# A change to a kernel

A Trainium2 kernel in raw Bass. Each change is traced through the code before it is run; then its result is given, and at the end why.

## The inputs

The reference program's inputs, by name, type and shape:

~~~text
x: float32 [50000, 160]
src: int32 [25000]
dst: int32 [25000]
edge_attr_10: float32 [25000, 10]
edge_attr_16: float32 [25000, 16]
edge_attr_4: float32 [25000, 4]
edge_attr_8: float32 [25000, 8]
node_vec1: float32 [50000, 1]
node_vec1_n2: float32 [50000, 1]
node_vec1_n3: float32 [50000, 1]
L0_gnn_W_sc_s: float32 [64, 64]
L0_gnn_W_sc_v: float32 [32, 32]
L0_gnn_W1_s: float32 [64, 64]
L0_gnn_W1_v: float32 [32, 32]
L0_gnn_W2_s: float32 [96, 64]
L0_gnn_W2_v: float32 [96, 32]
L0_gnn_W3: float32 [96, 1]
L0_gnn_fcW1: float32 [8, 64]
L0_gnn_fcW2: float32 [64, 192]
L1_gnn_W_si0: float32 [64, 64]
L1_gnn_W_si1: float32 [32, 32]
L1_gnn_W_l1_0: float32 [64, 64]
L1_gnn_W_l1_1: float32 [32, 32]
L1_gnn_W_l2_00: float32 [64, 64]
L1_gnn_W_l2_10: float32 [32, 64]
L1_gnn_W_l2_01: float32 [64, 32]
L1_gnn_W_l2_11: float32 [32, 32]
L1_gnn_W_fc1: float32 [10, 100]
L1_gnn_W_fc2: float32 [100, 192]
L2_gnn_Wfc1: float32 [16, 64]
L2_gnn_Wfc2: float32 [64, 192]
L2_gnn_Wsc0: float32 [64, 64]
L2_gnn_Wsc1: float32 [32, 32]
L2_gnn_Wl1_0: float32 [64, 64]
L2_gnn_Wl1_1: float32 [32, 32]
L2_gnn_Wl2_s: float32 [96, 64]
L2_gnn_Wl2_v: float32 [96, 32]
L2_gnn_Wa: float32 [96, 1]
L3_gnn_Ws_sc_a: float32 [64, 64]
L3_gnn_Wv_sc_a: float32 [32, 32]
L3_gnn_Ws_sc_c: float32 [64, 64]
L3_gnn_Wv_sc_c: float32 [32, 32]
L3_gnn_Ws_l1_a: float32 [64, 64]
L3_gnn_Wv_l1_a: float32 [32, 32]
L3_gnn_Ws_l1_c: float32 [64, 64]
L3_gnn_Wv_l1_c: float32 [32, 32]
L3_gnn_W_fc1: float32 [10, 100]
L3_gnn_W_fc2: float32 [100, 192]
L3_gnn_Ws_l2_a: float32 [96, 96]
L3_gnn_Wv_l2_a: float32 [96, 96]
L3_gnn_Ws_l2_c: float32 [96, 96]
L3_gnn_Wv_l2_c: float32 [96, 96]
L3_gnn_Ws_l3: float32 [96, 64]
L3_gnn_Wv_l3: float32 [96, 32]
~~~

## The kernel

This version passes the check below. Parts that the changes do not touch are left out, as marked.

~~~python
import numpy as np
import concourse.bass as bass
from concourse import mybir
from contextlib import ExitStack
N_NODES, N_EDGES = 50000, 25000
S, V = 64, 32
F = S + 3 * V
XW = F + 4
P = 128
BT = 4
NBLK = 100
NP = NBLK * BT * P
NPAIR = 98
NT = 2 * NPAIR
EP = NT * P
EA = 38
RING = 4
AW = 2 + F
AW3 = 2 * F
# ... lines 20 to 23 left out
C_S, C_X = float(np.sin(np.pi / 8.0)), float(np.cos(np.pi / 8.0))
EPS = 1e-5
# ... lines 26 to 31 stand in the diff
    dict(rad=8, at=4, hid=64, silu=True, hs=r(8), w=r(64), fs=r(64), fv=r(32), sc=r(64), scv=r(32),
         conv=r(10) * r(96), extra=0.1 * r(10) * r(96), groups=1),
    dict(rad=10, at=12, hid=100, silu=False, hs=r(10), w=float(np.sqrt(2.0)) * r(100), fs=r(64), fv=r(32),
         sc=r(64), scv=r(32), conv=0.5 * 0.25 * r(96), extra=1.0, groups=1),
# ... lines 36 to 48 left out
def back(k, turn, lag):
    return (k - lag) % RING, turn + (k - lag) // RING
def steps(eng, first, last, steady, body):
    lo, hi = steady
    for q in range(first, lo):
        body(q, q % RING, q // RING)
    with eng.Fori(0, (hi - lo) // RING) as i:
        for k in range(RING):
            body(i * RING + (lo + k), k, i + lo // RING)
    for q in range(hi, last):
        body(q, q % RING, q // RING)
def within(q, lo, hi):
    return lo <= q < hi if isinstance(q, int) else True
def wait(eng, sem, value):
    if isinstance(value, int) and value <= 0:
        return
    eng.wait_ge(sem, value)
def alone(eng, passed):
    eng.sem_inc(passed, 1)
def build(nc, nodes, pairs, eattr, w, out):
    f32, i32 = mybir.dt.float32, mybir.dt.int32
    ALU, ACT, AX = mybir.AluOpType, mybir.ActivationFunctionType, mybir.AxisListType
    ctx = ExitStack()
    with ctx:
        def sb(name, shape, dt=f32):
            return ctx.enter_context(nc.sbuf_tensor(name, shape, dt))
        def sem(name):
            return ctx.enter_context(nc.semaphore(name))
# ... lines 77 to 80 left out
        agg3 = nc.dram_tensor("aggregates_3", (NP, AW3), f32, kind="Internal").ap()
# ... lines 82 to 85 left out
        same_all = sb("same_all", [P, EP])
        meta_all = sb("meta_all", [P, NPAIR, 16])
# ... lines 88 to 101 stand in the diff
        sidx = sb("sidx", [P, RING, 2])
        xg = sb("xg", [P, RING, 2, XC])
        xT = sb("xT", [P, 2, 512])
# ... lines 105 to 107 left out
        msg = sb("msg", [P, 2, 2, 4, MR])
        dprod = sb("dprod", [P, 2, 3, 32])
# ... lines 110 to 129 stand in the diff
        pairs0 = part(0, 512).bitcast(i32)
        prev0 = part(512, 512).bitcast(i32)
# ... lines 132 to 151 left out
        sort_pair = arena[:, 7020:7022].bitcast(i32)
        sort_attr = arena[:, 7024:7024 + EA]
# ... lines 154 to 160 stand in the diff
        dcol_turned = sem("dcol_turned")
        copied, sort_dma, pos_ready, sort_io, sort_chain = (sem("copied"), sem("sort_dma"), sem("pos_ready"),
                                                            sem("sort_io"), sem("sort_chain"))
        ranks_free = sem("ranks_free")
        bcast_in, scattered, iota_ready = sem("bcast_in"), sem("scattered"), sem("iota_ready")
        records_ready = sem("records_ready")
        stage_zero, rows_in, attr_in0, stage_in = sem("stage_zero"), sem("rows_in"), sem("attr_in0"), sem("stage_in")
# ... lines 168 to 174 left out
        zeroed, zeroed3 = sem("zeroed"), sem("zeroed3")
        meta_in, ea_in, sidx_in = sems("meta_in", RING), sems("ea_in", RING), sems("sidx_in", RING)
        gathered, spread = sems("gathered", RING), sems("spread", RING)
        turned, turned_out = sem("turned"), sem("turned_out")
        h_ready, h_act, f_ready, w_ready = sem("h_ready"), sem("h_act"), sem("f_ready"), sem("w_ready")
        y_ready, wy_ready, dprod_ready, msg_ready = sem("y_ready"), sem("wy_ready"), sem("dprod_ready"), sem("msg_ready")
        fa_out, f_summed = sem("fa_out"), sem("f_summed")
# ... lines 182 to 194 stand in the diff
        EDGE_STEADY, POOL_STEADY = (4, 96), (8, 96)
        NODE_STEADY = (4, NBLK)
# ... lines 197 to 200 left out
        def node_count(l, b):
            return b + (l * NBLK + 1)
        def node_slot(l, turn):
            return turn + (l * (NBLK // RING) + 1)
        block = ctx.enter_context(nc.Block())
        N_ROWS_IN, N_STAGE = 5, 0
        def weight_loads():
            g = lambda n: w[n]
            loads = []
            for l, L in enumerate(LAYERS):
                names = [
# ... lines 212 to 220 left out
                    dict(fc1='L3_gnn_W_fc1', fc2='L3_gnn_W_fc2', s=['L3_gnn_Ws_l1_a', 'L3_gnn_Ws_l1_c'],
                         v=['L3_gnn_Wv_l1_a', 'L3_gnn_Wv_l1_c'], cs=['L3_gnn_Ws_sc_a', 'L3_gnn_Ws_sc_c'],
                         cv=['L3_gnn_Wv_sc_a', 'L3_gnn_Wv_sc_c'], l2s=None, l2v=None, ex=None),
                ][l]
                st = STAGE[l]
                loads.append((fc1[l][100:100 + L["rad"], :], g(names['fc1'])))
# ... lines 227 to 241 stand in the diff
                        row += g(n).shape[0]
                    row = 1
# ... lines 244 to 258 left out
            return loads
        STAGE, col = [], 0
# ... lines 261 to 267 stand in the diff
            STAGE.append(st)
        assert col <= 4096
        LOADS = weight_loads()
        flat = lambda ap: ap.rearrange("e c -> (e c)")
# ... lines 272 to 275 left out
        def _(sp):
# ... lines 277 to 302 left out
            for l in range(4):
                L = LAYERS[l]
                def edge_loads(q, k, turn):
                    if within(q, 0, NPAIR):
                        pair = (NPAIR - 1) - q
                        if not isinstance(q, int):
                            pair = sp.snap(pair)
                        ea = rec_attr.rearrange("(q t p) c -> p q t c", t=2, p=P)
                        wait(sp, msg_ready, edge_count(l, q - RING))
                        alone(sp, passed["sp"])
                        sp.dma_start(meta[:, k, :], meta_all[:, bass.ds(pair, 1), :]
                                     .rearrange("p o c -> p (o c)")).then_inc(meta_in[k], 16)
                        sp.dma_start(xg[:, k, :, XW:XW + L["rad"]],
                                     ea[:, bass.ds(pair, 1), :, L["at"]:L["at"] + L["rad"]]
                                     .rearrange("p o t c -> p (o t) c")).then_inc(ea_in[k], 16)
                    if within(q, 4, NPAIR + 4):
                        pair = (NPAIR + 3) - q
                        if not isinstance(q, int):
                            pair = sp.snap(pair)
                        if l or within(q, 8, NPAIR + 8):
                            kk, tt = back(k, turn, 8)
                            wait(sp, spread[kk], slot_count(l, kk, tt) * 32)
                            alone(sp, passed["sp"])
                        sp.dma_start(sidx[:, k, :], meta_all[:, bass.ds(pair, 1), 2:4]
# ... lines 327 to 337 stand in the diff
                for k in range(RING):
                    sp.wait_ge(spread[k], 32 * slot_uses[k] * (l + 1))
# ... lines 340 to 346 stand in the diff
                    sp.dma_start(abuf[:, k].rearrange("p t c -> p (t c)"),
                                 arows[bass.ds(b, 1)].rearrange("o p c -> (o p) c")).then_inc(a_in[k], 16)
# ... lines 349 to 356 stand in the diff
            gp.wait_ge(ident_a, 1)
            gp.affine_select(out=ident[:, :], in_=ident[:, :], compare_op=ALU.not_equal, fill=1.0, base=0,
                             pattern=[[-1, P]], channel_multiplier=1).then_inc(ident_ready, 1)
            gp.dma_start(rec_pairs.rearrange("(q e) c -> q (e c)", q=P), pairs.rearrange("(q e) c -> q (e c)", q=P)).then_inc(copied, 16)
# ... lines 361 to 385 left out
            for l in range(4):
                def edge_moves(q, k, turn):
# ... lines 388 to 394 left out
                    if within(q, 6, NPAIR + 6):
                        kk, tt = back(k, turn, 6)
                        gp.wait_ge(tot_out, edge_count(l, q - 6))
                        gp.wait_ge(sidx_in[kk], slot_count(l, kk, tt) * 16)
                        alone(gp, passed["gp"])
                        for t in range(2):
                            at = bass.IndirectOffsetOnAxis(ap=sidx[:, kk, t:t + 1].bitcast(i32), axis=0)
                            gp.indirect_dma_start(agg if l < 3 else agg3, at, tot[:, kk, t, 0:aw[l]], None,
                                                  bounds_check=NP - 1, oob_is_err=False).then_inc(spread[kk], 16)
# ... lines 404 to 473 stand in the diff
            pe.wait_ge(viol_ready, 1)
            nc.tensor.matmul(bank[0][0:1, 0:1], viol, ones[0:NPAIR, 0:1], start=True, stop=True).then_inc(viol_summed, 1)
# ... lines 476 to 504 left out
            for l in range(4):
# ... lines 506 to 510 left out
                def edge_products(q, k, turn):
# ... lines 512 to 562 left out
                        second_map(1)
# ... lines 564 to 575 stand in the diff
                            last = nc.tensor.matmul(bank[2][:, t * 192:(t + 1) * 192], hT[0:L["hid"], k2, t * P:(t + 1) * P],
# ... lines 577 to 582 left out
                pe.wait_ge(msg_ready, edge_count(l, NPAIR - 1))
# ... lines 584 to 614 stand in the diff
            act.wait_ge(meta_ready, 1)
            act.wait_ge(weights_ready, 1)
            for l in range(4):
                L = LAYERS[l]
                G = L["groups"]
                fb = [bank[3], bank[3]] if G == 1 else [bank[3], bank[4]]
# ... lines 621 to 668 left out
                def node_copies(b, k, turn):
                    if within(b, 0, NBLK):
                        base = b * 2 + 2 * l * NBLK
# ... lines 672 to 691 stand in the diff
            def link(ins):
                count[0] += 1
                ins.then_inc(chain, 1)
# ... lines 695 to 701 stand in the diff
            nc.vector.tensor_copy(dst0, pairs0.rearrange("q (e c) -> q e c", c=2)[:, :, 1])
# ... lines 703 to 706 left out
            nc.vector.tensor_scalar(flag, bank[0][0:1, 0:1], 0.5, None, ALU.is_gt).then_inc(flag_ready, 1)
# ... lines 708 to 778 left out
            dve.engine_nop().then_inc(meta_ready, 1)
            dve.wait_ge(stage_in, 16 * len(LOADS))
            scaled = lambda to, of, c: nc.vector.tensor_scalar(to, of, float(c), None, ALU.mult)
            for l, L in enumerate(LAYERS):
                st, hid, G = STAGE[l], L["hid"], L["groups"]
                scaled(fc2[l][:, 0:160], stage[0:hid, st['fc2']:st['fc2'] + 160], L["w"])
# ... lines 785 to 795 stand in the diff
                        scaled(w2[l][:, t, 0:1], stage[0:MR, o:o + 1], L["extra"])
# ... lines 797 to 817 left out
            for l in range(4):
                L = LAYERS[l]
                G = L["groups"]
                def edge_vectors(q, k, turn):
# ... lines 822 to 849 left out
                    else:
                        dve.wait_ge(fa_out, q + 1)
                        for t in range(2):
                            last = nc.vector.scalar_tensor_tensor(out=fsum[:, k2, t, :], in0=bank[3 + t][:, F:2 * F],
# ... lines 854 to 866 left out
                    dve.wait_ge(dprod_ready, edge_count(l, q))
# ... lines 868 to 944 stand in the diff
    a = {n: np.asarray(v) for n, v in inputs.items()}
    rows = lambda n, fill=0: np.full((n, 1), fill)
# ... lines 947 to 950 left out
    pairs = np.stack([np.concatenate([a["src"], np.zeros(pad, np.int32)]),
                      np.concatenate([a["dst"], np.full(pad, N_NODES, np.int32)])], axis=1)
# ... lines 953 to 963 left out
~~~

## The check

Each version is built for the chip and then run in the instruction-level simulator with its race detector on. The run must end, and the outputs must be finite and agree with the reference within bounds. A version can fail by a data race, a semaphore race, a deadlock, NaN or inf, wrong values, a read of memory that it has not written, or a refusal by the build. The simulator fills memory that was never written with NaN and refuses most reads of bytes that still belong to an earlier tile.

## Change 1, to the kernel above

~~~diff
--- before.py
+++ after.py
@@ -26,6 +26,7 @@
 SORT_COLS = 784
 TWO_PI_HI = 6.28125
 TWO_PI_LO = float(2 * np.pi - 6.28125)
+GUESS = float(0x5f3759df)
 ROUND = 12582912.0
 r = lambda n: float(1.0 / np.sqrt(float(n)))
 LAYERS = [
@@ -88,14 +89,16 @@
         dst_col = sb("dst_col", [P, NPAIR, 2])
         ident = sb("ident", [P, P])
         ones = sb("ones", [P, 1])
-        eps = sb("eps", [P, 1])
+        half_pi = sb("half_pi", [P, 1])
         zeros = sb("zeros", [P, 2025])
         fc1 = [sb(f"fc1_{l}", [P, L["hid"]]) for l, L in enumerate(LAYERS)]
         fc2 = [sb(f"fc2_{l}", [L["hid"], 192]) for l, L in enumerate(LAYERS)]
         w1s = [sb(f"w1s_{l}", [S, L["groups"] * S]) for l, L in enumerate(LAYERS)]
         w1v = [sb(f"w1v_{l}", [96, L["groups"] * 96]) for l, L in enumerate(LAYERS)]
-        scs = [sb(f"scs_{l}", [S, L["groups"] * S]) for l, L in enumerate(LAYERS)]
-        scv = [sb(f"scv_{l}", [96, L["groups"] * 96]) for l, L in enumerate(LAYERS)]
+        sc_head = [sb(f"sc_head_{l}", [P, F]) for l in range(3)]
+        sc_tail = [sb(f"sc_tail_{l}", [P, 96]) for l in range(3)]
+        scs3 = sb("scs_3", [S, 2 * S])
+        scv3 = sb("scv_3", [96, 2 * 96])
         aw = [AW, AW, AW, AW3]
         w2 = [sb(f"w2_{l}", [MR, 2, aw[l]]) for l in range(4)]
         meta = sb("meta", [P, RING, 16])
@@ -110,20 +113,22 @@
         fsum = sb("fsum", [P, 2, 2, F])
         aggT = sb("aggT", [MR, 2, 512])
         tot = sb("tot", [P, RING, 2, AW3])
-        arena = sb("arena", [P, RING * BT * (XW + AW + F)])
+        arena = sb("arena", [P, RING * BT * (XW + AW + XW)])
         o1 = RING * BT * XW
         o2 = o1 + RING * BT * AW
         xn = arena[:, 0:o1].rearrange("p (r t c) -> p r t c", r=RING, t=BT)
         an = arena[:, o1:o2].rearrange("p (r t c) -> p r t c", r=RING, t=BT)
-        yn = arena[:, o2:o2 + RING * BT * F].rearrange("p (r t c) -> p r t c", r=RING, t=BT)
+        yn = arena[:, o2:o2 + RING * BT * XW].rearrange("p (r t c) -> p r t c", r=RING, t=BT)
         an3 = same_all[:, 0:RING * BT * AW3].rearrange("p (r t c) -> p r t c", r=RING, t=BT)
         stats = sb("stats", [P, 2, BT, 6])
         mv = sb("mv", [P, RING, BT, 2])
-        std = sb("std", [P, RING, BT])
+        var = sb("var", [P, 2, BT])
+        newton = sb("newton", [P, 2, 3, BT])
         rstd = sb("rstd", [P, RING, BT])
         shift = sb("shift", [P, RING, BT])
         gates = sb("gates", [P, RING, BT, 2])
-        trig = sb("trig", [P, RING, 6, 2, BT])
+        trig = sb("trig", [P, RING, 6, BT])
+        waves = sb("waves", [P, RING, 2, BT])
         inv_count = sb("inv_count", [P, RING, 2, BT])
         def part(a, n, rows=NPAIR):
             return arena[0:rows, a:a + n]
@@ -154,7 +159,7 @@
         attr_rows = same_all[0:NPAIR, 4096:4096 + 256 * EA]
         stage = same_all[:, 0:4096]
         bank = [ctx.enter_context(nc.psum_tensor(f"bank{i}", [P, 512], f32)) for i in range(8)]
-        passed = {e: sem(f"passed_{e}") for e in ("sp", "gp", "pe", "dve")}
+        passed = {e: sem(f"passed_{e}") for e in ("sp", "gp", "pe", "dve", "act")}
         filled = sem("filled")
         given_in, given_seen = sem("given_in"), sem("given_seen")
         viol_ready, viol_summed, flag_ready = sem("viol_ready"), sem("viol_summed"), sem("flag_ready")
@@ -182,13 +187,15 @@
         carried_tot = sem("carried_tot")
         summed, summed_out = sems("summed", 2), sems("summed_out", 2)
         tot_ready, carried, tot_out = sems("tot_ready", 2), sems("carried", 2), sem("tot_out")
-        y_half, y_part, count_max = sem("y_half"), sem("y_part"), sem("count_max")
-        TRIG_OPS = 12
+        y_part, count_max = sem("y_part"), sem("count_max")
+        TRIG_OPS = 8
         PC2 = TRIG_OPS * NBLK
+        ROOT_OPS = 11
         x_in, a_in, stored = sems("x_in", RING), sems("a_in", RING), sems("stored", RING)
         nturned, nturned_out, sc_ready = sem("nturned"), sem("nturned_out"), sem("sc_ready")
+        abs_ready, gated, pair_summed, attr_copied = sem("abs_ready"), sem("gated"), sem("pair_summed"), sem("attr_copied")
         y_stt, y_sum, stats_ready, mv_ready = sem("y_stt"), sem("y_sum"), sem("stats_ready"), sem("mv_ready")
-        std_ready, rstd_ready, shift_ready, normed = sem("std_ready"), sem("rstd_ready"), sem("shift_ready"), sem("normed")
+        root_chain, shift_ready, normed = sem("root_chain"), sem("shift_ready"), sem("normed")
         gates_ready, trig_ready, sin_ready, count_ready, pool_chain = (sem("gates_ready"), sem("trig_ready"),
                                                                        sem("sin_ready"), sem("count_ready"), sem("pool_chain"))
         slot_uses = [len(range(k, NPAIR, RING)) for k in range(RING)]
@@ -227,15 +234,23 @@
                 o, f = st['fc2'], g(names['fc2'])
                 for at, a, b in ((0, 0, 64), (64, 128, 160), (96, 64, 128), (160, 160, 192)):
                     loads.append((stage[0:L["hid"], o + at:o + at + b - a], f[:, a:b]))
-                for key, name in (('w1s', 's'), ('scs', 'cs')):
+                for key, name in (('w1s', 's'), ('scs', 'cs'))[0:1 if l < 3 else 2]:
                     for j, n in enumerate(names[name]):
                         loads.append((stage[0:S, st[key] + j * S:st[key] + (j + 1) * S], g(n)))
-                for key, name in (('w1v', 'v'), ('scv', 'cv')):
+                for key, name in (('w1v', 'v'), ('scv', 'cv'))[0:1 if l < 3 else 2]:
                     for j, n in enumerate(names[name]):
                         for d in range(3):
                             c = st[key] + j * 96 + d * V
                             loads.append((stage[d:d + 3 * (V - 1) + 1:3, c:c + V], g(n)))
                 if l < 3:
+                    loads.append((stage[0:S, st['head']:st['head'] + S], g(names['cs'][0])))
+                    for d in range(3):
+                        of = g(names['cv'][0])
+                        cut = -(-(64 - d) // 3)
+                        c, row = st['head'] + S + d * V, S + d
+                        loads.append((stage[row:row + 3 * (cut - 1) + 1:3, c:c + V], of[0:cut, :]))
+                        c, row = st['tail'] + d * V, 96 + 3 * cut + d - 64
+                        loads.append((stage[row:row + 3 * (V - cut - 1) + 1:3, c:c + V], of[cut:V, :]))
                     o, row = st['w2'], 1
                     for n in names['l2s']:
                         loads.append((stage[row:row + g(n).shape[0], o + 2:o + 2 + S], g(n)))
@@ -261,7 +276,8 @@
         for l, L in enumerate(LAYERS):
             st = {}
             for key, width in (('fc2', 192), ('w1s', L["groups"] * S), ('w1v', L["groups"] * 96),
-                               ('scs', L["groups"] * S), ('scv', L["groups"] * 96),
+                               ('scs' if l == 3 else 'head', 2 * S if l == 3 else F),
+                               ('scv' if l == 3 else 'tail', 2 * 96 if l == 3 else 96),
                                ('w2', AW) if l < 3 else ('l2', 480 + 4 * MR)):
                 st[key] = col
                 col += width
@@ -327,11 +343,13 @@
                                      .rearrange("p o c -> p (o c)")).then_inc(sidx_in[k], 16)
                 if l == 0:
                     sp.wait_ge(meta_ready, 1)
-                steps(sp, 0, NPAIR + 4, POOL_STEADY, edge_loads)
-                if l == 0:
-                    z3 = flat(agg3).rearrange("(c p n) -> c p n", p=P, n=2000)
-                    for c in range(NP * AW3 // (P * 2000)):
-                        sp.dma_start(z3[c], zeros[:, 0:2000]).then_inc(zeroed3, 16)
+                z3 = flat(agg3).rearrange("(c p n) -> c p n", c=NBLK, p=P)
+                def edge_loads_and_zeros(q, k, turn):
+                    edge_loads(q, k, turn)
+                    if l == 1 and within(q, 0, NBLK):
+                        c = q if isinstance(q, int) else sp.snap(q)
+                        sp.dma_start(z3[bass.ds(c, 1)].rearrange("o p n -> (o p) n"), zeros[:, 0:BT * AW3]).then_inc(zeroed3, 16)
+                steps(sp, 0, NPAIR + 4, POOL_STEADY, edge_loads_and_zeros)
                 xrows = xtab[l].rearrange("(b p t) c -> b p (t c)", p=P, t=BT)
                 arows = (agg if l < 3 else agg3).rearrange("(b p t) c -> b p (t c)", p=P, t=BT)
                 abuf = an if l < 3 else an3
@@ -340,7 +358,7 @@
                 def node_loads(b, k, turn):
                     if not isinstance(b, int):
                         b = sp.snap(b)
-                    wait(sp, stored[k], node_slot(l, turn - 1) * 16)
+                    wait(sp, y_sum, node_count(l, b - RING))
                     alone(sp, passed["sp"])
                     sp.dma_start(xn[:, k].rearrange("p t c -> p (t c)"),
                                  xrows[bass.ds(b, 1)].rearrange("o p c -> (o p) c")).then_inc(x_in[k], 16)
@@ -349,8 +367,7 @@
                 steps(sp, 0, NBLK, NODE_STEADY, node_loads)
             for k in range(RING):
                 sp.wait_ge(stored[k], 16 * 4 * (NBLK // RING))
-            for c in (zeroed3,):
-                sp.wait_ge(c, 16 * (NP * AW3 // (P * 2000)))
+            sp.wait_ge(zeroed3, 16 * NBLK)
         @block.gpsimd
         def _(gp):
             gp.memset(ident[:, :], 0.0).then_inc(ident_a, 1)
@@ -404,70 +421,68 @@
                 if l == 0:
                     gp.wait_ge(zeroed, 16 * (NP * AW // (P * 2025)))
                 if l == 3:
-                    gp.wait_ge(zeroed3, 16 * (NP * AW3 // (P * 2000)))
+                    gp.wait_ge(zeroed3, 16 * NBLK)
                 for k in range(RING):
                     wait(gp, stored[k], l * (NBLK // RING) * 16)
                 steps(gp, 0, NPAIR + 6, POOL_STEADY, edge_moves)
+                G = LAYERS[l]["groups"]
                 to = out if l == 3 else xtab[l + 1]
                 xrows = to.rearrange("(b p t) c -> b p t c", p=P, t=BT)
                 def node_moves(b, k, turn):
-                    if within(b, 0, NBLK):
-                        gp.wait_ge(x_in[k], node_slot(l, turn) * 16)
+                    if within(b, 3, NBLK + 3):
+                        kk, tt = back(k, turn, 3)
+                        done = b - 3
+                        if not isinstance(b, int):
+                            done = gp.snap(done)
+                        gp.wait_ge(normed, node_count(l, b - 3))
+                        width = F if l == 3 else XW
+                        gp.dma_start(xrows[bass.ds(done, 1)].rearrange("o p t c -> (o p) t c"),
+                                     yn[:, kk, :, 0:width]).then_inc(stored[kk], 16)
+                    if not within(b, 0, NBLK):
+                        return
+                    gp.wait_ge(x_in[k], node_slot(l, turn) * 16)
+                    x0 = xn[:, k, :, F]
+                    def link(ins, at):
+                        ins.then_inc(pool_chain, 1)
+                        gp.wait_ge(pool_chain, at)
+                        alone(gp, passed["gp"])
+                    if l < 3:
+                        wait(gp, stored[k], node_slot(l, turn - 1) * 16)
+                        alone(gp, passed["gp"])
+                        gp.tensor_copy(yn[:, k, :, F:XW], xn[:, k, :, F:XW]).then_inc(attr_copied, 1)
+                    if l != 1:
+                        wait(gp, y_sum, node_count(l, b - RING))
                         gp.wait_ge(a_in[k], node_slot(l, turn) * 16)
-                        x0 = xn[:, k, :, F]
-                        base = lambda n: (l * NBLK + b) * n if isinstance(b, int) else b * n + l * NBLK * n
-                        if l == 2:
-                            gp.wait_ge(count_ready, b + 1)
-                            wait(gp, y_sum, node_count(l, b - RING))
-                            gp.tensor_tensor(gates[:, k, :, 0], x0, inv_count[:, k, 1, :], ALU.mult).then_inc(pool_chain, 1)
-                            gp.wait_ge(pool_chain, PC2 + b * 3 + 1)
-                            alone(gp, passed["gp"])
-                            gp.tensor_tensor(gates[:, k, :, 1], gates[:, k, :, 0], gates[:, k, :, 0], ALU.mult).then_inc(pool_chain, 1)
-                            gp.wait_ge(pool_chain, PC2 + b * 3 + 2)
-                            alone(gp, passed["gp"])
-                            gp.tensor_tensor(gates[:, k, :, 0], gates[:, k, :, 1], an[:, k, :, 0], ALU.mult).then_inc(pool_chain, 1)
-                            gp.wait_ge(pool_chain, PC2 + b * 3 + 3)
-                            alone(gp, passed["gp"])
-                            gp.engine_nop().then_inc(gates_ready, 1)
-                        if l == 3:
-                            wait(gp, y_sum, node_count(l, b - RING))
-                            gp.tensor_tensor(gates[:, k, :, 0], x0, xn[:, k, :, F + 2], ALU.mult)
-                            gp.tensor_tensor(gates[:, k, :, 1], xn[:, k, :, F + 1], xn[:, k, :, F + 2], ALU.mult).then_inc(gates_ready, 1)
-                        if l == 0:
-                            T = trig[:, k]
-                            n = [0]
-                            def link(ins):
-                                ins.then_inc(pool_chain, 1)
-                                n[0] += 1
-                                gp.wait_ge(pool_chain, b * TRIG_OPS + n[0])
-                                alone(gp, passed["gp"])
-                            wait(gp, y_sum, node_count(l, b - RING))
-                            link(gp.tensor_tensor(T[:, 0, 0, :], an[:, k, :, 0], x0, ALU.mult))
-                            link(gp.tensor_copy(T[:, 0, 1, :], T[:, 0, 0, :]))
-                            link(gp.tensor_scalar(T[:, 1, 0, :], T[:, 0, 0, :], float(0.5 / np.pi), None, ALU.mult))
-                            link(gp.tensor_scalar(T[:, 1, 1, :], T[:, 1, 0, :], 0.25, None, ALU.add))
-                            link(gp.tensor_scalar(T[:, 2], T[:, 1], ROUND, None, ALU.add))
-                            link(gp.tensor_scalar(T[:, 1], T[:, 2], ROUND, None, ALU.subtract))
-                            link(gp.tensor_scalar(T[:, 2], T[:, 1], TWO_PI_HI, None, ALU.mult))
-                            link(gp.tensor_tensor(T[:, 3], T[:, 0], T[:, 2], ALU.subtract))
-                            link(gp.tensor_scalar(T[:, 2], T[:, 1], TWO_PI_LO, None, ALU.mult))
-                            link(gp.tensor_tensor(T[:, 4], T[:, 3], T[:, 2], ALU.subtract))
-                            link(gp.tensor_scalar(T[:, 4, 1, :], T[:, 4, 1, :], float(np.pi / 2), None, ALU.add))
-                            link(gp.tensor_scalar(T[:, 3], T[:, 4], 3.1415925, -3.1415925, ALU.min, ALU.max))
-                            gp.engine_nop().then_inc(trig_ready, 1)
-                            gp.wait_ge(sin_ready, b + 1)
-                            gp.tensor_tensor(gates[:, k, :, 0], T[:, 5, 0, :], x0, ALU.mult)
-                            gp.tensor_tensor(gates[:, k, :, 1], T[:, 5, 1, :], x0, ALU.mult).then_inc(gates_ready, 1)
-                    if within(b, 2, NBLK + 2):
-                        kk, tt = back(k, turn, 2)
-                        b2 = b - 2
-                        if not isinstance(b, int):
-                            b2 = gp.snap(b2)
-                        gp.wait_ge(normed, node_count(l, b - 2))
-                        width = F if l == 3 else XW
-                        gp.dma_start(xrows[bass.ds(b2, 1)].rearrange("o p t c -> (o p) t c"),
-                                     xn[:, kk, :, 0:width]).then_inc(stored[kk], 16)
-                steps(gp, 0, NBLK + 2, NODE_STEADY, node_moves)
+                        alone(gp, passed["gp"])
+                    if l == 0:
+                        angle, turns, rounded, less, rest, clipped = (trig[:, k, n] for n in range(6))
+                        at = b * TRIG_OPS
+                        link(gp.tensor_tensor(angle, an[:, k, :, 0], x0, ALU.mult), at + 1)
+                        link(gp.tensor_scalar(turns, angle, float(0.5 / np.pi), ROUND, ALU.mult, ALU.add), at + 2)
+                        link(gp.tensor_scalar(rounded, turns, ROUND, None, ALU.subtract), at + 3)
+                        link(gp.tensor_scalar(turns, rounded, TWO_PI_HI, None, ALU.mult), at + 4)
+                        link(gp.tensor_tensor(less, angle, turns, ALU.subtract), at + 5)
+                        link(gp.tensor_scalar(turns, rounded, TWO_PI_LO, None, ALU.mult), at + 6)
+                        link(gp.tensor_tensor(rest, less, turns, ALU.subtract), at + 7)
+                        link(gp.tensor_scalar(clipped, rest, 3.1415925, -3.1415925, ALU.min, ALU.max), at + 8)
+                        gp.engine_nop().then_inc(trig_ready, 1)
+                        gp.wait_ge(sin_ready, b + 1)
+                        gp.tensor_tensor(gates[:, k, :, 0], waves[:, k, 0, :], x0, ALU.mult)
+                        gp.tensor_tensor(gates[:, k, :, 1], waves[:, k, 1, :], x0, ALU.mult).then_inc(gates_ready, 1)
+                    if l == 2:
+                        gp.wait_ge(count_ready, b + 1)
+                        alone(gp, passed["gp"])
+                        at = b * 2 + PC2
+                        link(gp.tensor_tensor(gates[:, k, :, 0], x0, inv_count[:, k, 1, :], ALU.mult), at + 1)
+                        link(gp.tensor_tensor(gates[:, k, :, 1], gates[:, k, :, 0], gates[:, k, :, 0], ALU.mult), at + 2)
+                        gp.tensor_tensor(gates[:, k, :, 0], gates[:, k, :, 1], an[:, k, :, 0], ALU.mult).then_inc(gates_ready, 1)
+                    if l == 3:
+                        gp.tensor_tensor(gates[:, k, :, 0], x0, xn[:, k, :, F + 2], ALU.mult)
+                        gp.tensor_tensor(gates[:, k, :, 1], xn[:, k, :, F + 1], xn[:, k, :, F + 2], ALU.mult).then_inc(gates_ready, 1)
+                        gp.wait_ge(gated, node_count(l, b))
+                        alone(gp, passed["gp"])
+                        gp.tensor_tensor(an3[:, k, :, 0:F], an3[:, k, :, 0:F], an3[:, k, :, F:2 * F], ALU.add).then_inc(pair_summed, 1)
+                steps(gp, 0, NBLK + 3, NODE_STEADY, node_moves)
         @block.tensor
         def _(pe):
             pe.wait_ge(ident_ready, 1)
@@ -564,12 +579,12 @@
                     if has_new:
                         wait(pe, msg_ready, edge_count(l, q - 1))
                         for t in range(2):
-                            for g in range(G):
-                                o = fo[t] + g * F
-                                nc.tensor.matmul(fb[t][:, o:o + S], xT[0:S, k2, t * P:(t + 1) * P],
-                                                 w1s[l][:, g * S:(g + 1) * S], start=True, stop=True)
-                                last = nc.tensor.matmul(fb[t][:, o + S:o + F], xT[0:96, k2, (2 + t) * P:(3 + t) * P],
-                                                        w1v[l][:, g * 96:(g + 1) * 96], start=True, stop=True)
+                            both = lambda ap: ap.rearrange("p (g c) -> p g c", g=G)
+                            to = both(fb[t][:, fo[t]:fo[t] + G * F])
+                            nc.tensor.matmul(to[:, :, 0:S], xT[0:S, k2, t * P:(t + 1) * P], both(w1s[l][:, :]),
+                                             start=True, stop=True)
+                            last = nc.tensor.matmul(to[:, :, S:F], xT[0:96, k2, (2 + t) * P:(3 + t) * P],
+                                                    both(w1v[l][:, :]), start=True, stop=True)
                         last.then_inc(f_ready, 1)
                         pe.wait_ge(h_act, edge_count(l, q))
                         for t in range(2):
@@ -584,31 +599,42 @@
                 if l == 3:
                     pe.wait_ge(carried_tot, edge_count(l, NPAIR - 1))
                 def node_products(b, k, turn):
-                    pe.wait_ge(x_in[k], node_slot(l, turn) * 16)
                     base = b * 2 + 2 * l * NBLK
+                    kk, tt = back(k, turn, 1)
+                    has_new, has_old = within(b, 0, NBLK), within(b, 1, NBLK + 1)
+                    if has_new:
+                        pe.wait_ge(x_in[k], node_slot(l, turn) * 16)
                     for d in range(2):
-                        wait(pe, nturned_out, base + (d - 1))
-                        for c, a in ((0, 0), (1, S)):
-                            for t in range(2):
-                                last = nc.tensor.transpose(bank[d][0:96, (2 * c + t) * P:(2 * c + t + 1) * P],
-                                                           xn[:, k, 2 * d + t, a:a + 96], ident[:, :])
-                        last.then_inc(nturned, 1)
-                    for d in range(2):
-                        pe.wait_ge(nturned_out, base + (d + 1))
+                        if has_new:
+                            wait(pe, nturned_out, base + (d - 1))
+                            alone(pe, passed["pe"])
+                            rows = P if G == 1 else 96
+                            for c, a in ((0, 0), (1, F - rows)):
+                                for t in range(2):
+                                    last = nc.tensor.transpose(bank[d][0:rows, (2 * c + t) * P:(2 * c + t + 1) * P],
+                                                               xn[:, k, 2 * d + t, a:a + rows], ident[:, :])
+                            last.then_inc(nturned, 1)
+                        if not has_old:
+                            continue
+                        pe.wait_ge(nturned_out, base + (d - 1))
                         if G == 1:
+                            wait(pe, y_stt, base + (d - 5))
+                        else:
                             wait(pe, y_stt, base + (d - 3))
-                        else:
-                            wait(pe, y_stt, base + (d - 1))
                         for t in range(2):
-                            for g in range(G):
-                                ob = bank[2 + 2 * (k % 2) + d] if G == 1 else bank[2 + 2 * d + t]
-                                o = t * F if G == 1 else g * F
-                                nc.tensor.matmul(ob[:, o:o + S], xT[0:S, d, t * P:(t + 1) * P],
-                                                 scs[l][:, g * S:(g + 1) * S], start=True, stop=True)
-                                last = nc.tensor.matmul(ob[:, o + S:o + F], xT[0:96, d, (2 + t) * P:(3 + t) * P],
-                                                        scv[l][:, g * 96:(g + 1) * 96], start=True, stop=True)
+                            ob = bank[2 + 2 * (kk % 2) + d] if G == 1 else bank[2 + 2 * d + t]
+                            head, tail = xT[:, d, t * P:(t + 1) * P], xT[:, d, (2 + t) * P:(3 + t) * P]
+                            if G == 1:
+                                nc.tensor.matmul(ob[:, t * F:(t + 1) * F], head, sc_head[l][:, :], start=True, stop=False)
+                                last = nc.tensor.matmul(ob[:, t * F + S:(t + 1) * F], tail[96:P, :], sc_tail[l][96:P, :],
+                                                        start=False, stop=True)
+                            else:
+                                both = lambda ap: ap.rearrange("p (g c) -> p g c", g=G)
+                                to = both(ob[:, 0:G * F])
+                                nc.tensor.matmul(to[:, :, 0:S], head[0:S, :], both(scs3[:, :]), start=True, stop=True)
+                                last = nc.tensor.matmul(to[:, :, S:F], tail[0:96, :], both(scv3[:, :]), start=True, stop=True)
                         last.then_inc(sc_ready, 1)
-                steps(pe, 0, NBLK, NODE_STEADY, node_products)
+                steps(pe, 0, NBLK + 1, NODE_STEADY, node_products)
                 pe.wait_ge(y_stt, 2 * NBLK * (l + 1))
         @block.scalar
         def _(act):
@@ -672,20 +698,37 @@
                         for d in range(2):
                             act.wait_ge(nturned, base + (d + 1))
                             wait(act, sc_ready, base + (d - 1))
-                            nc.scalar.activation(xT[0:96, d, :], bank[d][0:96, :], ACT.Copy).then_inc(nturned_out, 1)
+                            rows = P if G == 1 else 96
+                            nc.scalar.activation(xT[0:rows, d, :], bank[d][0:rows, :], ACT.Copy).then_inc(nturned_out, 1)
                         if l == 0:
                             act.wait_ge(trig_ready, b + 1)
-                            nc.scalar.activation(trig[:, k, 5], trig[:, k, 3], ACT.Sin).then_inc(sin_ready, 1)
-                    if within(b, 1, NBLK + 1):
-                        kk, tt = back(k, turn, 1)
-                        act.wait_ge(mv_ready, node_count(l, b - 1))
-                        nc.scalar.activation(std[:, kk, :], mv[:, kk, :, 1], ACT.Sqrt, bias=eps[:, :]).then_inc(std_ready, 1)
-                        act.wait_ge(shift_ready, node_count(l, b - 1))
+                            wait(act, gates_ready, b + (1 - RING))
+                            nc.scalar.activation(trig[:, k, 0], trig[:, k, 5], ACT.Abs).then_inc(abs_ready, 1)
+                            nc.scalar.activation(waves[:, k, 0, :], trig[:, k, 5], ACT.Sin)
+                            act.wait_ge(abs_ready, b + 1)
+                            nc.scalar.activation(waves[:, k, 1, :], trig[:, k, 0], ACT.Sin, scale=-1.0,
+                                                 bias=half_pi[:, :]).then_inc(sin_ready, 1)
+                    if within(b, 2, NBLK + 2):
+                        kk, tt = back(k, turn, 2)
+                        act.wait_ge(shift_ready, node_count(l, b - 2))
                         for t in range(BT):
-                            last = nc.scalar.activation(xn[:, kk, t, 0:F], yn[:, kk, t, :], ACT.Identity,
+                            last = nc.scalar.activation(yn[:, kk, t, 0:F], yn[:, kk, t, 0:F], ACT.Identity,
                                                         bias=shift[:, kk, t:t + 1], scale=rstd[:, kk, t:t + 1])
                         last.then_inc(normed, 1)
-                steps(act, 0, NBLK + 1, NODE_STEADY, node_copies)
+                    if within(b, 0, NBLK):
+                        if l == 1:
+                            act.wait_ge(x_in[k], node_slot(l, turn) * 16)
+                            act.wait_ge(a_in[k], node_slot(l, turn) * 16)
+                        else:
+                            act.wait_ge(gates_ready, b + {0: 1, 2: NBLK + 1, 3: 2 * NBLK + 1}[l])
+                        alone(act, passed["act"])
+                        for g in range(G):
+                            for j in range(BT):
+                                gate = xn[:, k, j, F:F + 1] if l == 1 else gates[:, k, j, g:g + 1]
+                                sums = an[:, k, j, 2:AW] if G == 1 else an3[:, k, j, g * F:(g + 1) * F]
+                                last = nc.scalar.activation(sums, sums, ACT.Copy, scale=gate)
+                        last.then_inc(gated, 1)
+                steps(act, 0, NBLK + 2, NODE_STEADY, node_copies)
         @block.vector
         def _(dve):
             count = [0]
@@ -695,7 +738,7 @@
                 dve.wait_ge(chain, count[0])
             nc.vector.memset(prev0, -1)
             nc.vector.memset(ones[:, :], 1.0)
-            nc.vector.memset(eps[:, :], EPS)
+            nc.vector.memset(half_pi[:, :], float(np.pi / 2))
             link(nc.vector.memset(zeros[:, :], 0.0))
             dve.engine_nop().then_inc(filled, 1)
             dve.wait_ge(given_in, 48)
@@ -785,11 +828,16 @@
                 scaled(fc2[l][:, 160:192], stage[0:hid, st['fc2'] + 160:st['fc2'] + 192], L["w"] * R3)
                 scaled(w1s[l][:, :], stage[0:S, st['w1s']:st['w1s'] + G * S], L["fs"])
                 scaled(w1v[l][:, :], stage[0:96, st['w1v']:st['w1v'] + G * 96], L["fv"])
-                scaled(scs[l][:, :], stage[0:S, st['scs']:st['scs'] + G * S], L["sc"])
-                for g in range(G):
-                    of = stage[0:96, st['scv'] + g * 96:st['scv'] + (g + 1) * 96]
-                    scaled(scv[l][:, g * 96:(g + 1) * 96].rearrange("p (v d) -> p v d", d=3),
-                           of.rearrange("p (d v) -> p v d", d=3), L["scv"])
+                mixed = lambda to, of: scaled(to.rearrange("p (v d) -> p v d", d=3),
+                                              of.rearrange("p (d v) -> p v d", d=3), L["scv"])
+                if l < 3:
+                    scaled(sc_head[l][:, 0:S], stage[:, st['head']:st['head'] + S], L["sc"])
+                    mixed(sc_head[l][:, S:F], stage[:, st['head'] + S:st['head'] + F])
+                    mixed(sc_tail[l][96:P, :], stage[96:P, st['tail']:st['tail'] + 96])
+                else:
+                    scaled(scs3[:, :], stage[0:S, st['scs']:st['scs'] + G * S], L["sc"])
+                    for g in range(G):
+                        mixed(scv3[:, g * 96:(g + 1) * 96], stage[0:96, st['scv'] + g * 96:st['scv'] + (g + 1) * 96])
                 if l < 3:
                     for t in range(2):
                         o = st['w2']
@@ -868,77 +916,90 @@
                     nc.vector.tensor_reduce(msg[:, k2, :, 0, 1 + S:97], dprod[:, :, :, :].rearrange("p t d v -> p t v d"),
                                             AX.X, ALU.add).then_inc(msg_ready, 1)
                 steps(dve, 0, NPAIR + 2, EDGE_STEADY, edge_vectors)
-                abuf = an if l < 3 else an3
                 def node_vectors(b, k, turn):
                     k2 = k % 2
                     base = b * 2 + 2 * l * NBLK
-                    def finish():
-                        kk, tt = back(k, turn, 1)
-                        dve.wait_ge(std_ready, node_count(l, b - 1))
-                        nc.vector.reciprocal(rstd[:, kk, :], std[:, kk, :]).then_inc(rstd_ready, 1)
-                        dve.wait_ge(rstd_ready, node_count(l, b - 1))
-                        nc.vector.scalar_tensor_tensor(out=shift[:, kk, :], in0=mv[:, kk, :, 0], scalar=-1.0,
-                                                       in1=rstd[:, kk, :], op0=ALU.mult, op1=ALU.mult).then_inc(shift_ready, 1)
-                    if not within(b, 0, NBLK):
-                        return finish()
-                    dve.wait_ge(x_in[k], node_slot(l, turn) * 16)
-                    if l == 2:
+                    kk, tt = back(k, turn, 1)
+                    v, (y, a, c) = var[:, kk % 2], (newton[:, kk % 2, n] for n in range(3))
+                    R = rstd[:, kk, :]
+                    stt = nc.vector.scalar_tensor_tensor
+                    ops = [lambda: nc.vector.tensor_scalar(v, mv[:, kk, :, 1], EPS, None, ALU.add),
+                           lambda: nc.vector.tensor_scalar(y.bitcast(i32), v.bitcast(i32), -0.5, GUESS, ALU.mult, ALU.add)]
+                    for n in range(3):
+                        ops += [lambda: stt(out=a, in0=y, scalar=-0.5, in1=v, op0=ALU.mult, op1=ALU.mult),
+                                lambda: nc.vector.tensor_tensor(c, a, y, ALU.mult),
+                                lambda to=y if n < 2 else R: stt(out=to, in0=c, scalar=1.5, in1=y, op0=ALU.add, op1=ALU.mult)]
+                    ops.append(lambda: stt(out=shift[:, kk, :], in0=mv[:, kk, :, 0], scalar=-1.0, in1=R,
+                                           op0=ALU.mult, op1=ALU.mult))
+                    done = [0]
+                    rooted = within(b, 1, NBLK + 1)
+                    def root(n=1):
+                        for _ in range(n):
+                            i = done[0]
+                            if not rooted or i > ROOT_OPS:
+                                return
+                            if i == 0:
+                                dve.wait_ge(mv_ready, node_count(l, b - 1))
+                                wait(dve, normed, node_count(l, b - 1 - RING))
+                            else:
+                                dve.wait_ge(root_chain, (b + (l * NBLK - 1)) * ROOT_OPS + i)
+                            alone(dve, passed["dve"])
+                            ops[i]().then_inc(root_chain if i < ROOT_OPS else shift_ready, 1)
+                            done[0] += 1
+                    def inverse_count(b, k, turn):
                         dve.wait_ge(a_in[k], node_slot(l, turn) * 16)
-                        wait(dve, gates_ready, b + (NBLK + 1 - RING))
                         nc.vector.tensor_scalar(inv_count[:, k, 0, :], an[:, k, :, 1], 1.0, None, ALU.max).then_inc(count_max, 1)
+                        root()
                         dve.wait_ge(count_max, b + 1)
                         nc.vector.reciprocal(inv_count[:, k, 1, :], inv_count[:, k, 0, :]).then_inc(count_ready, 1)
-                    if l == 0:
-                        dve.wait_ge(gates_ready, b + 1)
-                    wait(dve, normed, node_count(l, b - RING))
-                    for d in range(2):
-                        dve.wait_ge(sc_ready, base + (d + 1))
-                        for t in range(2):
-                            j = 2 * d + t
-                            g = gates[:, k, j, 1:2] if l == 0 else xn[:, k, j, F:F + 1]
-                            ob = bank[2 + 2 * (k % 2) + d][:, t * F:(t + 1) * F] if G == 1 else bank[2 + j][:, 0:F]
-                            last = nc.vector.scalar_tensor_tensor(out=yn[:, k, j, :], in0=ob, scalar=g,
-                                                                  in1=xn[:, k, j, 0:F], op0=ALU.mult, op1=ALU.add)
+                    if within(b, 0, NBLK):
+                        if l == 2 and isinstance(b, int) and b == 0:
+                            inverse_count(b, k, turn)
+                        if l == 2 and within(b, 0, NBLK - 1):
+                            inverse_count(b + 1, (k + 1) % RING, turn + (k + 1) // RING)
+                        root()
+                        dve.wait_ge(x_in[k], node_slot(l, turn) * 16)
+                        if l == 0:
+                            dve.wait_ge(gates_ready, b + 1)
+                        wait(dve, stored[k], node_slot(l, turn - 1) * 16)
+                        alone(dve, passed["dve"])
+                        for d in range(2):
+                            dve.wait_ge(sc_ready, base + (d + 1))
+                            for g in range(G):
+                                for t in range(2):
+                                    j = 2 * d + t
+                                    gate = gates[:, k, j, 1:2] if l == 0 else xn[:, k, j, F + g:F + g + 1]
+                                    ob = bank[2 + 2 * (k % 2) + d][:, t * F:(t + 1) * F] if G == 1 else \
+                                        bank[2 + j][:, g * F:(g + 1) * F]
+                                    last = stt(out=yn[:, k, j, 0:F], in0=ob, scalar=gate,
+                                               in1=(xn if g == 0 else yn)[:, k, j, 0:F], op0=ALU.mult, op1=ALU.add)
+                                    if t == 1:
+                                        last.then_inc(y_stt if g == G - 1 else y_part, 1)
+                                    root()
+                                if g < G - 1:
+                                    dve.wait_ge(y_part, b * 2 + (d + 1))
                         if G == 1:
-                            last.then_inc(y_stt, 1)
+                            dve.wait_ge(gated, node_count(l, b))
                         else:
-                            last.then_inc(y_half, 1)
-                            dve.wait_ge(y_half, b * 2 + (d + 1))
-                            for t in range(2):
-                                j = 2 * d + t
-                                last = nc.vector.scalar_tensor_tensor(out=yn[:, k, j, :], in0=bank[2 + j][:, F:2 * F],
-                                                                      scalar=xn[:, k, j, F + 1:F + 2], in1=yn[:, k, j, :],
-                                                                      op0=ALU.mult, op1=ALU.add)
-                            last.then_inc(y_stt, 1)
-                        if d == 0 and within(b, 1, NBLK):
-                            finish()
-                    dve.wait_ge(a_in[k], node_slot(l, turn) * 16)
-                    if l == 2:
-                        dve.wait_ge(gates_ready, b + (NBLK + 1))
-                    if l == 3:
-                        dve.wait_ge(gates_ready, b + (2 * NBLK + 1))
-                    dve.wait_ge(y_stt, base + 2)
-                    for g in range(G):
+                            dve.wait_ge(pair_summed, b + 1)
+                        dve.wait_ge(y_stt, base + 2)
+                        gated_sums = an[:, k, :, 2:AW] if G == 1 else an3[:, k, :, 0:F]
+                        nc.vector.tensor_tensor(yn[:, k, :, 0:F], yn[:, k, :, 0:F], gated_sums, ALU.add).then_inc(y_sum, 1)
+                        root()
+                        dve.wait_ge(y_sum, node_count(l, b))
                         for j in range(BT):
-                            gate = xn[:, k, j, F:F + 1] if l == 1 else gates[:, k, j, g:g + 1]
-                            a = abuf[:, k, j, 2:AW] if G == 1 else abuf[:, k, j, g * F:(g + 1) * F]
-                            last = nc.vector.scalar_tensor_tensor(out=yn[:, k, j, :], in0=a, scalar=gate, in1=yn[:, k, j, :],
-                                                                  op0=ALU.mult, op1=ALU.add)
-                        if g < G - 1:
-                            last.then_inc(y_part, 1)
-                            dve.wait_ge(y_part, b + 1)
-                    last.then_inc(y_sum, 1)
-                    dve.wait_ge(y_sum, node_count(l, b))
-                    for j in range(BT):
-                        last = nc.vector.bn_stats(stats[:, k2, j, :], yn[:, k, j, :])
-                    last.then_inc(stats_ready, 1)
-                    dve.wait_ge(stats_ready, node_count(l, b))
-                    alone(dve, passed["dve"])
-                    for j in range(BT):
-                        last = nc.vector.bn_aggr(mv[:, k, j, :], stats[:, k2, j, :])
-                    last.then_inc(mv_ready, 1)
-                steps(dve, 0, NBLK + 1, NODE_STEADY, node_vectors)
-_INTS = ["pairs"]
+                            last = nc.vector.bn_stats(stats[:, k2, j, :], yn[:, k, j, 0:F])
+                            if j == BT - 1:
+                                last.then_inc(stats_ready, 1)
+                            root()
+                    root(ROOT_OPS + 1)
+                    if within(b, 0, NBLK):
+                        dve.wait_ge(stats_ready, node_count(l, b))
+                        alone(dve, passed["dve"])
+                        for j in range(BT):
+                            last = nc.vector.bn_aggr(mv[:, k, j, :], stats[:, k2, j, :])
+                        last.then_inc(mv_ready, 1)
+                steps(dve, 0, NBLK + 1, NODE_STEADY if l != 2 else (4, NBLK - 4), node_vectors)
 def kernel(**inputs):
     import concourse.bacc as bacc
     from concourse.bass_utils import run_bass_kernel_spmd
~~~

### Trace

1. Hunks in diff order.
   - `GUESS` is added. `eps` becomes `half_pi`.
   - `scs`/`scv` become `sc_head`/`sc_tail` for layers 0-2 and `scs3`/`scv3` for layer 3.
   - `yn` widens from F=160 to XW=164 columns. `std` gives way to `var` and `newton`; `trig` shrinks and `waves` is added.
   - New semaphores: `passed["act"]`, `abs_ready`, `gated`, `pair_summed`, `attr_copied`, `root_chain`.
   - Stage loads and columns change for the new weights.
   - `agg3` zeroing moves into layer 1's edge loop.
   - `node_loads` drops its wait on `stored[k]` and waits on `y_sum`.
   - gp copies the attribute columns into `yn`, stores from `yn` three trips late, and shortens the trig chain.
   - PE merges group matmuls, delays node products by one trip, and splits the contraction into head and tail.
   - ACT does both sines, normalises in place in `yn`, and scales the sums.
   - DVE computes the inverse root by iteration and adds the gated sums.

2. Stage width. Each G=1 layer takes 192+64+96+160+96+162 = 770 columns. Three give 2310. Layer 3 takes 192+128+192+128+192+480+388 = 1708. The total is 4018, inside `assert col <= 4096`.

3. Do the head and tail rows match the transposes? For G=1, `rows` is 128 and the second transpose starts at channel F-128 = 32. Its rows 96..127 hold channels 128..159. For d=0 `cut` is 22, so head rows are 64, 67, ..., 127; the first tail row is 96+66+0-64 = 98, which is channel 130 = 64+3*22. For d=1, `cut` is 21 and the row is 96, channel 128 = 64+63+1. For d=2, `cut` is 21, row 97, channel 129. The two parts cover K=160 exactly.

4. Accumulation. The head matmul writes 160 columns with `start=True`; the tail adds to columns 64..159 with `start=False`. The second t uses `start=True` in the same bank. The Trainium skill's PSUM page says this clears bits over the bank but leaves data alone. The first t's group has already issued its tail, and matmuls complete in program order, so no partial sum is lost.

5. `agg3` zeros: NP*AW3/(100*128) = 1280 = BT*AW3, and `zeros` has 2025 columns. There are 100 transfers, and layer 3's gp waits for `16 * NBLK`. Layer 1 runs q over 0..101 and `within(q, 0, NBLK)` admits 0..99; steady trips end at 96, so none is miscounted. This matches.

6. Can the new order of engines deadlock? At trip b, DVE's last root operation publishes `shift_ready` for b-1; ACT normalises b-2 before gating b; gp stores b-3. DVE at b waits `stored[k]` for b-4, which gp issues at b-1 after `normed` b-4, an ACT event of trip b-2. In layer 3 ACT needs `gates_ready` b, which gp signals before it waits `gated` b. In layer 2 `inverse_count` for b+1 needs the aggregate load of b+1, which needs only `y_sum` b-3. No cycle appears.

7. Root chain. Twelve operations are listed: 0..10 increment `root_chain`, and number 11 increments `shift_ready`. The wait for operation i is `(b + l*NBLK - 1)*11 + i`; b=1, l=0 gives i, and b=2 gives 11+i. Correct. `var` and `newton` alternate on `kk % 2`, all on DVE and chained. `rstd` reuse waits on `normed` of b-1-RING.

8. Sine buffers. ACT writes `trig[:, k, 0]` after `trig_ready` b, so gp's chain on `angle` has ended. `waves` reuse waits `gates_ready` at b+1-RING = b-3 increments, which is tile b-4. gp's next `angle` write at b waits `y_sum` of b-4; DVE got there through `gated` and `gates_ready`, and that followed `sin_ready`. These close.

9. New lifetime of `xn[:, k]`. Previously the slot was reloaded after `stored[k]`, which came from a DMA out of `xn`. Now the load is guarded by `wait(sp, y_sum, node_count(l, b - RING))`. Every reader of tile b-4 must therefore finish before DVE's `y_sum` b-4. The readers are PE's transposes, DVE's `in1` and its scalar `gate`, ACT's gates in layer 1, gp's angle and gate products, and gp's new `gp.tensor_copy(yn[:, k, :, F:XW], xn[:, k, :, F:XW])`.

10. PE: `sc_ready` depends on `nturned_out`, which depends on `nturned`, so DVE's wait covers the transposes. ACT: `gated` is waited before the sum. DVE's own reads precede through `y_stt`. These are closed.

11. Is the gp copy ordered before `y_sum`? Its increment is `attr_copied`. That name is created by this diff, so no left-out line can wait on it, and no printed line does.
    - Layer 0: the copy precedes the chain that ends in `gates_ready` b, waited by DVE (`dve.wait_ge(gates_ready, b + 1)`). An indirect order exists through gp's instruction sequence.
    - Layer 2: `gates_ready` also follows the copy, and ACT waits it before `gated`.
    - Layer 3 makes no copy.
    - Layer 1: `if l != 1` skips the remaining work, so gp's trip consists of the store of b-3, the wait on `x_in[k]`, the wait on `stored[k]`, and the copy. Nothing after it signals another engine within that trip.

12. Layer 1, tile 4 (slot 0), traced. DVE's path to `y_sum` of tile 4 runs through `x_in[0]`, `stored[0]` of tile 0, `sc_ready`, `gated` and `y_stt`. ACT's `gated` in layer 1 waits `x_in[k]` and `a_in[k]`. PE waits `x_in` and its own turnover. None waits for gp's copy of tile 4. SP then loads tile 8 into `xn[:, 0]`, columns 0..163, on `y_sum` of tile 4. gp's copy of tile 4 reads columns 160..163 of the same slot. The first trips show the same: tile 0's copy against tile 4's load.

13. Could `stored` supply the order? DVE at tile 4 waits the store of tile 0, which gp issues at trip 3, before its copy of tile 4 at trip 4. It proves tile 0's copy issued, not tile 4's. SP's load of tile 8 has no `stored` wait any more. So gp may stand behind while SP overwrites the attributes, and a write and a read of the same SBUF bytes have no path between them.

14. The other end of that copy: gp's store reads `yn[:, kk, :, 0:width]` after `normed`, an ACT event over columns 0..159 only. In layer 1 columns 160..163 rest on gp program order from trip b to b+3. Since `attr_copied` is never awaited, completion of the copy is not established by a semaphore there either. The GPSIMD page of the Trainium skill warns that consecutive Pool instructions are no barrier between its cores.

15. Weighing: shapes, banks, weights and chains hold. The unordered pair in layer 1, gp's attribute read against SP's reload of `xn`, exists on every schedule as a missing order, though values may often survive it. A race detector is expected to report it before any value check; the unawaited copy-to-store pair is a second gap.

Verdict before the run: it fails with a data race (chance of passing: 10 in 100).

### Result

The version failed with a data race.

~~~text
RaceCondition: Single-core race (core 0)
WRITE(arena) without proper synchronization with prior op READ(arena) which is Pool instruction #2096, but this WRITE is only synchronized with Pool instructions through #1700. The current op is SDMA packets on HWDGE queue of SP (qSPDynamicHW) engines 0,1,2,3,4,5,6,7,8,9,10,11,12,13,14,15 (#1035 on engine 0).
Prior Instruction I-2607 :  PL TensorCopy out=[dt.float32@arena_set+5376:[[7840, 128], [164, 4], [1, 4]]] in=[dt.float32@arena_set+160:[[7840, 128], [164, 4], [1, 4]]]  update:S[attr_copied]++1
Current Instruction I-823 :  SP DMACopy out=[dt.float32@arena_set:[[7840, 128], [1, 656]], R64[SP_bcreg0_lo:SP_bcreg0_hi]] in=[dt.float32@x_after_0_set:R[SP_tmp_821][[656, 128], [1, 656]], R64[SP_bcreg0_lo:SP_bcreg0_hi]] queue=qSPDynamicHW mode=Copy oob_is_err=True cce_op=AluOpType.bypass single_packet=False ant_dge_precooked=True  update:S[x_in0]+=16
~~~

## Trying a fix

Steps 11 to 13 found this fault. Pool #2096 is the slot 0 `gp.tensor_copy`: its input starts at 160, its output at 5376 = 5216 + 160. I-823 reloads `xn[:, 0]` in layer 1. `attr_copied` must hold back that load and, as step 14 adds, the store of `yn`.

~~~diff
--- before.py
+++ after.py
@@ -360,4 +360,6 @@
                         b = sp.snap(b)
                     wait(sp, y_sum, node_count(l, b - RING))
+                    if l < 3:
+                        wait(sp, attr_copied, node_count(l, b - RING))
                     alone(sp, passed["sp"])
                     sp.dma_start(xn[:, k].rearrange("p t c -> p (t c)"),
@@ -436,4 +438,7 @@
                             done = gp.snap(done)
                         gp.wait_ge(normed, node_count(l, b - 3))
+                        if l < 3:
+                            gp.wait_ge(attr_copied, node_count(l, b - 3))
+                            alone(gp, passed["gp"])
                         width = F if l == 3 else XW
                         gp.dma_start(xrows[bass.ds(done, 1)].rearrange("o p t c -> (o p) t c"),
~~~

`attr_copied` rises once per tile in layers 0 to 2, so `node_count` names the right copy. Layer 3 makes none, and its first loads follow layer 2's copies through `gates_ready`, `gated` and `y_sum`. Both waits name copies from earlier trips, so no cycle forms. The remaining risk is a second fault that the first race hid, in the weight layout, the root chain or another buffer; the printed counts for these agree. Chance of passing: 80 in 100.

The patched version passed the check.

The pass confirms that both waits together satisfy the check; the patched version was not run on a chip. The patch cures the fault. Only layer 1's copies lacked the order: in layers 0 and 2 `gates_ready` and `pool_chain` already follow the copy, so the waits for those layers' copies repeat it. The early reload on `y_sum` and the stores from `yn` stay. The first hunk was not run without the second, so the run does not prove that the second is needed.

## Why change 1 failed

The rule, from the message: a write must be synchronized with another engine's prior read of the same bytes. Before the change `wait(sp, stored[k], ...)` gave that order. The attributes were never copied then: the store read them out of `xn` itself, and the reload waited for that store.

A chip has the same gap: the Trainium skill's architecture page calls unsynced concurrent access a real hazard. Wrong attributes would need gp to lag; not run.

The trace in hindsight. The verdict before the run was right, by the real cause. Steps 11 and 12 decided it.

Two false steps. The first is step 2, "Layer 3 takes 192+128+192+128+192+480+388 = 1708" and "The total is 4018". With MR = 98 the 388 becomes 392, the sum is 1704 and the total 4014, still under 4096. The 388 rested on MR = 97, inferred because its definition is left out. The second is in step 11, "`if l != 1` skips the remaining work": that test guards only two waits and an `alone`, and the gate work is under `if l == 0`, `if l == 2` and `if l == 3`; the step's conclusion, that nothing follows the copy in a layer 1 trip, holds.

Step 14's second gap, copy to store in layer 1, is not named by the message. The patched version closes it with `gp.wait_ge(attr_copied, node_count(l, b - 3))`.

To carry over. When a buffer's reload is moved to an earlier semaphore, list every reader of the slot and trace, layer by layer, a path from its completion to the reload, through that semaphore or another wait; an increment that nobody awaits, such as `attr_copied` here, gives none.
